# A change to a kernel

A Trainium2 kernel in Tile for eight cores. Each change is traced through the code before it is run; then its result is given, and at the end why.

## The inputs

From the reference program:

~~~python
kernel_name = 'mk_conv_preact_d2_conv_nchw512_r2_0f2770'
~~~

The reference program's inputs, by name, type and shape, before any split over the cores:

~~~text
x: bfloat16 [2, 256, 32, 32]
L0_conv_norm_w: bfloat16 [256]
L0_conv_norm_b: bfloat16 [256]
L0_conv_in_proj_w: bfloat16 [1024, 256]
L0_conv_conv_w: bfloat16 [512, 1, 4]
L0_conv_conv_b: bfloat16 [512]
L0_conv_x_proj_w: bfloat16 [48, 512]
L0_conv_dt_proj_w: bfloat16 [512, 16]
L0_conv_dt_proj_b: bfloat16 [512]
L0_conv_A_log: bfloat16 [512, 16]
L0_conv_D: bfloat16 [512]
L0_conv_out_proj_w: bfloat16 [256, 512]
L1_conv_qkv_w: bfloat16 [768, 256]
L1_conv_dw_w: bfloat16 [768, 1, 5, 5]
L1_conv_pw_w: bfloat16 [96, 8, 8]
L1_conv_proj_w: bfloat16 [256, 512]
L1_conv_bn_gamma: bfloat16 [256]
L1_conv_bn_beta: bfloat16 [256]
L1_conv_bn_mean: bfloat16 [256]
L1_conv_bn_var: bfloat16 [256]
~~~

## The kernel

This version passes the check below.

~~~python
import numpy as np
import ml_dtypes
import concourse.bass as bass
from concourse import mybir
from concourse.libnrt import PhysicalAddress, logical_to_physical_core_id
from concourse.replica_groups import get_dma_mask_from_physical
F32 = mybir.dt.float32
BF16 = mybir.dt.bfloat16
ACT = mybir.ActivationFunctionType
ALU = mybir.AluOpType
GROUP = ("core_b", "hbm")
TOKENS = 1024
FRONT = 512
SCAN = [(0, 512), (512, 384), (896, 128)]
BLOCKS = 16
SKEW = 6
DECAY = 2
POOL_PAIRS = [{1, 3}, {0, 2, 4}, {0, 1, 2, 3, 4}]
ENGINES = {mybir.EngineType.PE, mybir.EngineType.DVE, mybir.EngineType.Activation, mybir.EngineType.Pool}
def input_shard_spec():
    return {
        "x": ("core_a", None, None, None),
        "L0_conv_conv_w": (GROUP, None, None),
        "L0_conv_conv_b": (GROUP,),
        "L0_conv_x_proj_w": (None, GROUP),
        "L0_conv_dt_proj_w": (GROUP, None),
        "L0_conv_dt_proj_b": (GROUP,),
        "L0_conv_A_log": (GROUP, None),
        "L0_conv_D": (GROUP,),
        "L1_conv_qkv_w": (GROUP, None),
        "L1_conv_dw_w": (GROUP, None, None, None),
        "L1_conv_pw_w": (GROUP, None, None),
    }
def _tables():
    p = np.arange(128)
    ident = np.eye(128)
    gather = (np.arange(248)[None, :] == p[:, None] // 16 + 120).astype(np.float64)
    bd8 = (p[:, None] // 8 == p[None, :] // 8).astype(np.float64)
    hm = (p[:, None] // 8 == np.arange(16)[None, :]).astype(np.float64)
    center = np.concatenate([ident - 1 / 256, np.full((128, 128), -1 / 256)], axis=1)
    fold = (p[:, None] % 64 == np.arange(64)[None, :]).astype(np.float64)
    early = np.concatenate([ident, center, gather, bd8, hm, fold], axis=1).astype(ml_dtypes.bfloat16)
    k = np.arange(96)
    head, part, chan = k // 24, (k % 24) // 8, k % 8
    q = np.arange(128)
    late = []
    for m in range(2):
        for c in range(2):
            want = np.where(q < 64, *[(1, 2), (2, 0)][m])
            match = (4 * c + head[:, None] == (q[None, :] % 64) // 8) & (part[:, None] == want[None, :])
            late += [match, match & (chan[:, None] == q[None, :] % 8)]
    place = (head[:, None] == np.arange(32)[None, :] // 8) & (chan[:, None] == np.arange(32)[None, :] % 8)
    late = np.concatenate(late + [place], axis=1).astype(ml_dtypes.bfloat16)
    gm = (bd8 / 8192).astype(np.float32)
    rep = np.zeros((8, 128, 128))
    for core in range(8):
        mine = (p // 64 == core // 4)[:, None]
        rep[core] = mine * (p[:, None] % 16 == p[None, :] % 16)
    return early, late, gm, rep.astype(ml_dtypes.bfloat16)
def kernel(tc, ins, outs):
    nc = tc.nc
    early_np, late_np, gm_np, rep_np = _tables()
    tabs = {k: nc.inline_tensor(v, name=k + "_tab") for k, v in [("early", early_np), ("late", late_np), ("gm", gm_np), ("rep", rep_np)]}
    with (
        tc.sbuf_pool(name="per", bufs=1) as per,
        tc.sbuf_pool(name="work", bufs=2) as work,
        tc.psum_pool(name="ps", bufs=2) as psum,
    ):
        dtr = [per.tile([128, FRONT], mybir.dt.float32r, name=f"dtr{k}") for k in range(2)]
        bcr = [per.tile([128, 2 * FRONT], BF16, name=f"bcr{k}") for k in range(2)]
        last = len(SCAN) - 1
        yr = [per.tile([128, 8, n if k == last else n // 8], BF16, name=f"yr{k}") for k, (_, n) in enumerate(SCAN)]
        xs = [per.tile([128, 8, 2, n // 8], BF16, name=f"xs{k}") for k, (_, n) in enumerate(SCAN[:last])]
        x2g = [per.tile([128, 8, 2, 2, n // 8], BF16, name=f"x2g{k}") for k, (_, n) in enumerate(SCAN[:last])]
        stg = [per.tile([128, 8, 8], F32, name=f"stg{k}") for k in range(last)]
        x2r = per.tile([128, 8, 2, 128], BF16, name="x2r")
        attr = per.tile([128, 8, 128], BF16, name="attr")
        finr = per.tile([128, 2, 2, TOKENS], BF16, name="finr")
        landing = dict(dtr=dtr, bcr=bcr, yr=yr, xs=xs, x2g=x2g, stg=stg, x2r=x2r, attr=attr, finr=finr)
        received = [t[:] for t in dtr + bcr + yr + xs + x2g + stg + [x2r, attr, finr]]
        with tc.collective(replica_groups=[list(range(8))], shared_outs=received, sems=3 * len(SCAN) + 8) as cc:
            sems = list(cc.sems)
            def exchange(*pairs, **pattern):
                sem = sems.pop()
                inc = sum(cc.remote_dma_broadcast_einops(dst, src, remote_sem=sem, **pattern) for dst, src in pairs)
                cc.wait_inc(sem, inc, acquire=[dst for dst, _ in pairs])
            def collect(pieces):
                slots = [sems.pop() for _ in pieces]
                for arm in tc.SwitchCoreId([mybir.EngineType.Pool]):
                    first = arm.logical - arm.logical % 8
                    phys = [logical_to_physical_core_id(first + r, arm.node_id_4) for r in range(8)]
                    masks = [get_dma_mask_from_physical(p, phys[0]) for p in phys]
                    root = PhysicalAddress.from_phys(phys[0], node_id=arm.node_id_4)
                    me = arm.logical % 8
                    for (src, land), sem in zip(pieces, slots):
                        cc.remote_dma(land[:, 128 * me : 128 * me + 128], src, remote_sem=sem, pid=root.pnc, routing_id=root.rid, dma_engine_mask=masks[me])
                    if me == 0:
                        for (_, land), sem in zip(pieces, slots):
                            cc.wait_inc(sem, sum(m.bit_count() for m in masks), acquire=[land])
            with tc.manual_schedule(engines=ENGINES):
                _body(tc, nc, ins, outs[0], tabs, per, work, psum, exchange, collect, **landing)
def _body(tc, nc, ins, out, tabs, per, work, psum, exchange, collect, dtr, bcr, yr, xs, x2g, stg, x2r, attr, finr):
    V, S, G, T = nc.vector, nc.scalar, nc.gpsimd, nc.tensor
    def bank(tag, dtype=F32):
        width = 512 if dtype == F32 else 1024
        return psum.tile([128, width], dtype, name="b" + tag, tag=tag, bufs=1 if tag in "yz" else 2)
    xall = per.tile([128, 2, TOKENS], BF16, name="xall")
    xt = [xall[:, c, :] for c in range(2)]
    xsrc = ins["x"][0].rearrange("c h w -> c (h w)")
    nc.sync.dma_start(out=xt[0], in_=xsrc[0:128, :])
    S.dma_start(out=xt[1], in_=xsrc[128:256, :])
    early = per.tile([128, tabs["early"].shape[1]], BF16, name="early")
    nc.sync.dma_start(out=early[:], in_=tabs["early"][:, :])
    cuts = np.cumsum([0, 128, 256, 248, 128, 16, 64])
    ident, center, gath, bd8, hm, fold = [early[:, a:b] for a, b in zip(cuts[:-1], cuts[1:])]
    rows_a = per.tile([7, 128], BF16, name="rows_a")
    for k, name in enumerate(["norm_w", "norm_b"]):
        G.dma_start(out=rows_a[2 * k : 2 * k + 2, :], in_=ins["L0_conv_" + name][:].rearrange("(c p) -> c p", p=128))
    for k, name in enumerate(["conv_b", "dt_proj_b", "D"]):
        G.dma_start(out=rows_a[4 + k : 5 + k, :], in_=ins["L0_conv_" + name][:].unsqueeze(0))
    cw = per.tile([128, 4], BF16, name="cw")
    G.dma_start(out=cw[:], in_=ins["L0_conv_conv_w"][:, 0, :])
    gm = per.tile([128, 128], F32, name="gm")
    nc.sync.dma_start(out=gm[:], in_=tabs["gm"][:, :])
    pid = nc.sync.partition_id()
    wi = per.tile([128, 2, 256], BF16, name="wi")
    wi_src = ins["L0_conv_in_proj_w"][:, :].rearrange("(s q p) c -> q p s c", s=2, q=4)
    nc.sync.dma_start(out=wi[:], in_=wi_src[bass.ds(pid % 4, 1)].rearrange("a p s c -> (a p) s c"))
    wx = per.tile([48, 128], BF16, name="wx")
    nc.sync.dma_start(out=wx[:], in_=ins["L0_conv_x_proj_w"][:, :])
    rep = per.tile([128, 128], BF16, name="rep")
    nc.sync.dma_start(out=rep[:], in_=tabs["rep"][bass.ds(pid, 1), :, :].rearrange("a p c -> (a p) c"))
    wdt = per.tile([128, 16], BF16, name="wdt")
    nc.sync.dma_start(out=wdt[:], in_=ins["L0_conv_dt_proj_w"][:, :])
    alog = per.tile([16, 128], BF16, name="alog")
    nc.sync.dma_start(out=alog[:], in_=ins["L0_conv_A_log"][:, :].rearrange("(k d) n -> k (d n)", k=16))
    wo = per.tile([128, 2, 512], BF16, name="wo")
    nc.sync.dma_start(out=wo[:], in_=ins["L0_conv_out_proj_w"][:, :].rearrange("(c p) d -> p c d", p=128))
    late = per.tile([96, tabs["late"].shape[1]], BF16, name="late")
    nc.sync.dma_start(out=late[:], in_=tabs["late"][:, :])
    dwn = per.tile([96, 2, 25], BF16, name="dwn")
    pwn = per.tile([96, 2, 8], BF16, name="pwn")
    nc.sync.dma_start(out=dwn[:], in_=ins["L1_conv_dw_w"][:, 0, :, :].rearrange("(c p) a b -> p c (a b)", c=2))
    nc.sync.dma_start(out=pwn[:], in_=ins["L1_conv_pw_w"][:, :, :].rearrange("(c g) o i -> (g o) c i", c=2))
    wq = per.tile([96, 2, 256], BF16, name="wq")
    nc.sync.dma_start(out=wq[:], in_=ins["L1_conv_qkv_w"][:, :].rearrange("(c p) d -> p c d", p=96))
    rows_b = per.tile([8, 128], BF16, name="rows_b")
    for k, name in enumerate(["gamma", "beta", "mean", "var"]):
        nc.sync.dma_start(out=rows_b[2 * k : 2 * k + 2, :], in_=ins["L1_conv_bn_" + name][:].rearrange("(c p) -> c p", p=128))
    wp = per.tile([128, 2, 4, 2, 64], BF16, name="wp")
    for c in range(2):
        for g in range(2):
            nc.sync.dma_start(
                out=wp[:, c, :, 1 - g, :],
                in_=ins["L1_conv_proj_w"][128 * c : 128 * c + 128, 256 * g : 256 * g + 256].rearrange("p (j i) -> p j i", j=4))
    eps = per.tile([128, 1], F32, name="eps")
    V.memset(eps[:], 1e-5)
    tiny = per.tile([128, 1], F32, name="tiny")
    V.memset(tiny[:], 1e-15)
    half = per.tile([128, 8], F32, name="half")
    V.memset(half[:], -0.5)
    preload = per.tile([128, 1], F32, name="preload")
    euler = per.tile([128, 16], F32, name="euler")
    V.memset(euler[:], float(np.e))
    ones = per.tile([128, 1], BF16, name="ones")
    V.memset(ones[:], 1.0 / 256.0)
    minus = per.tile([128, 1], BF16, name="minus")
    V.memset(minus[:], -1.0 / 256.0)
    blank = per.tile([128, 512], BF16, name="blank")
    V.memset(blank[:], 0.0)
    xin = per.tile([128, TOKENS + 4], BF16, name="xin")
    V.memset(xin[:, 0:4], 0.0)
    warm = per.tile([128, 2], F32, name="warm")
    S.activation(warm[:, 0:1], eps[:], ACT.Abs_reciprocal_sqrt, bias=eps[:])
    grp, grp_v, grp_s, grp_g = [e.snap(e.partition_id() // 4) for e in [T, V, S, G]]
    def heat(n, tag="z", width=512):
        t = bank(tag)
        for _ in range(n):
            T.matmul(t[:, 0:width], blank[:, 0:128], blank[:, 0:width], start=True, stop=True)
    def put(t, views):
        col = 0
        for v in views:
            rows, width = v.shape[0], v.free_size()
            T.transpose(t[0:width, col : col + rows], v, ident[0:rows, 0:rows])
            col += rows
    def inverse_std(dst, low):
        S.activation(dst, low, ACT.Abs_reciprocal_sqrt, bias=eps[0 : low.shape[0], :], scale=-1.0)
    def group_sum(g, stats, first, final):
        T.matmul(g[:, 0:4], gm[:], stats, start=first, stop=final)
    def group_scale(g, name):
        low = per.tile([128, 2], F32, name=name + "v")
        mean = per.tile([128, 2], F32, name=name + "m")
        for c in range(2):
            V.tensor_scalar(low[:, c : c + 1], g[:, c : c + 1], g[:, c : c + 1], g[:, 2 + c : 3 + c], ALU.mult, ALU.subtract)
        scale = per.tile([128, 2], F32, name=name + "s")
        inverse_std(scale[:], low[:])
        V.tensor_copy(mean[:], g[:, 0:2])
        shift = per.tile([128, 2], F32, name=name + "t")
        return mean, scale, shift
    def group_shift(mean, scale, shift):
        V.scalar_tensor_tensor(shift[:], mean[:], -1.0, scale[:], ALU.mult, ALU.mult)
    def token_stats(src, sq, n):
        nb = n // 128
        st = bank("g")
        for w, pair in enumerate([src, sq]):
            for b in range(nb):
                for c in range(2):
                    T.matmul(st[:, nb * w + b : nb * w + b + 1], pair[c][:, 128 * b : 128 * b + 128], ones[:], start=(c == 0), stop=(c == 1))
        return st
    def token_scale(st, n, dst):
        m, nb = min(n, 128), max(n // 128, 1)
        var = work.tile([128, 4], F32, name="lnv")
        v = var[0:m, 0:nb]
        V.tensor_copy(v, st[0:m, 0:nb])
        yield
        V.tensor_tensor(v, v, v, ALU.mult)
        yield
        V.tensor_tensor(v, v, st[0:m, nb : 2 * nb], ALU.subtract)
        inverse_std(dst, v)
    def run(*steps):
        live = list(steps)
        while live:
            live = [g for g in live if next(g, live) is not live]
    def spread(cols, n):
        bc = bank("g")
        for b in range(n // 128):
            T.matmul(bc[:, 128 * b : 128 * b + 128], cols[:, b : b + 1].to_broadcast([128, 128]), ident, start=True, stop=True)
        return bc
    def centered(src, mats, n, tags):
        res = [bank(tag) for tag in tags]
        for o in range(2):
            for c in range(2):
                T.matmul(res[o][:, 0:n], mats(o, c), src[c], start=(c == 0), stop=(c == 1))
        return res
    img = [per.tile([128, 36, 36], BF16, name=f"img{m}") for m in range(2)]
    vT = per.tile([128, 8, 130], BF16, name="vT")
    taps = [per.tile([128, 25, 32], BF16, name=f"taps{m}") for m in range(2)]
    bnf = per.tile([128, 4, 2], F32, name="bnf")
    small = {}
    for m in range(2):
        flat = img[m][:].rearrange("p a b -> p (a b)")
        G.memset(flat[:, 0:74], 0.0)
        G.memset(flat[:, 70 : 70 + 36 * 33].rearrange("p (a b) -> p a b", b=36)[:, :, 0:4], 0.0)
        G.memset(flat[:, 36 * 34 - 2 :], 0.0)
    G.memset(vT[:, :, 128:130], 1.0)
    heat(7)
    xg = [per.tile([128, TOKENS], BF16, name=f"xg{c}") for c in range(2)]
    xc = per.tile([128, TOKENS], BF16, name="xc")
    sz = per.tile([128, TOKENS], BF16, name="sz")
    st1 = per.tile([128, 5], F32, name="st1")
    for c in range(2):
        V.tensor_scalar(xg[c][:], xt[c], 1.0, 0.0, ALU.mult, ALU.add, accum_out=st1[:, c : c + 1])
        part = slice(0, TOKENS if c == 0 else 704)
        S.activation((xc if c == 0 else sz)[:, part], xt[c][:, part], ACT.Square, accum_out=st1[:, 2 + c : 3 + c])
    half_x = xt[1][:, 704:]
    V.scalar_tensor_tensor(xin[:, 4 + 704 :], half_x, 1.0, half_x, ALU.mult, ALU.mult, accum_out=st1[:, 4:5])
    g = bank("g")
    group_sum(g, st1[:, 0:4], True, False)
    T.matmul(g[:, 3:4], gm[:], st1[:, 4:5], start=False, stop=True)
    m1, s1, _ = group_scale(g, "g1")
    heat(3)
    t = bank("y", BF16)
    put(t, [rows_a[:]])
    vec = per.tile([128, 7], F32, name="vec")
    vecb = per.tile([128, 7], BF16, name="vecb")
    S.copy(vecb[:], t[:, 0:7])
    S.copy(vec[:], t[:, 0:7])
    tw = bank("dt")
    for c in range(2):
        T.matmul(tw[:, 128 * c : 128 * c + 128], vecb[:, c : c + 1].to_broadcast([128, 128]), ident, start=True, stop=True)
    wrow = per.tile([128, 2, 128], BF16, name="wrow")
    S.copy(wrow[:].rearrange("p a b -> p (a b)"), tw[:, 0:256])
    cmat = per.tile([128, 2, 2, 128], BF16, name="cmat")
    for o in range(2):
        for c in range(2):
            G.tensor_tensor(cmat[:, o, c, :], wrow[:, o, :], center[:, 0:128] if o == c else center[:, 128:256], ALU.mult)
    wdr = per.tile([128, 8, 16], BF16, name="wdr")
    G.tensor_copy(wdr[:], wdt[:].unsqueeze(1).to_broadcast([128, 8, 16]))
    bounds = per.tile([128, 2, 2], F32, name="bounds")
    G.tensor_scalar(bounds[:, 0, :], vec[:, 2:4], -1.0, -10.0, ALU.mult, ALU.add)
    G.tensor_scalar(bounds[:, 1, :], vec[:, 2:4], -1.0, 10.0, ALU.mult, ALU.add)
    cdiag = per.tile([128, 5, 128], BF16, name="cdiag")
    cwf = per.tile([128, 4], F32, name="cwf")
    G.tensor_copy(cwf[:], cw[:])
    for k in range(4):
        G.tensor_scalar(cdiag[:, k, :], ident, cwf[:, k : k + 1], None, ALU.mult)
    bin_ = per.tile([128, 2], F32, name="bin")
    wxT = per.tile([128, 48], BF16, name="wxT")
    dtp = [per.tile([16, FRONT], mybir.dt.float32r, name=f"dtp{k}") for k in range(2)]
    bcp = [per.tile([16, 2, FRONT], BF16, name=f"bcp{k}") for k in range(2)]
    fr = [slice(FRONT * k, FRONT * k + FRONT) for k in range(2)]
    sq, pu, pz, st, bc, xl = {}, {}, {}, {}, {}, {}
    def apply_group(k):
        for c in range(2):
            V.tensor_scalar(xg[c][:, fr[k]], xt[c][:, fr[k]], m1[:, c : c + 1], s1[:, c : c + 1], ALU.subtract, ALU.mult)
        yield
        for c in range(2):
            V.tensor_scalar(xg[c][:, fr[k]], xg[c][:, fr[k]], 10.0, -10.0, ALU.min, ALU.max)
            yield
    def stats(k):
        st[k] = token_stats([xg[c][:, fr[k]] for c in range(2)], [q[:] for q in sq[k]], FRONT)
    def normalize(k):
        xl[k] = []
        for o in range(2):
            v = work.tile([128, FRONT], BF16, name=f"xl{o}")
            xl[k].append(v)
            V.tensor_tensor(v[:], pu[k][o][:], rrow[k][:], ALU.mult)
            yield
            V.tensor_scalar(v[:], v[:], bounds[:, 0, o : o + 1], bounds[:, 1, o : o + 1], ALU.max, ALU.min)
            yield
    rrow = {}
    def row(k):
        bc = spread(invb[k], FRONT)
        rrow[k] = work.tile([128, FRONT], BF16, name="rrow")
        S.copy(rrow[k][:], bc[:])
    def in_proj(k, s):
        for c in range(2):
            T.matmul(pz[k][s][:], wiT[:, 2 * s + c, :], xl[k][c][:], start=(c == 0), stop=(c == 1))
    def causal_conv(k, tag):
        pc = bank(tag)
        for j in range(4):
            T.matmul(pc[:], cdiag[:, j, :], xin[:, 1 + fr[k].start + j : 1 + fr[k].stop + j], start=(j == 0), stop=(j == 3))
        return pc
    def x_proj(k):
        pd = [bank(tag) for tag in "yzg"]
        for w in range(3):
            T.matmul(pd[w][0:16, :], wxT[:, 16 * w : 16 * w + 16], xc[:, fr[k]], start=True, stop=True)
        return pd
    def send_front(k):
        exchange((dtr[k][:], dtp[k][:]), repeat="R p f -> S (R p) f")
        exchange((bcr[k][:], bcp[k][:].rearrange("p a f -> p (a f)")), repeat="R p f -> S (R p) f")
    invb = [per.tile([128, 4], BF16, name=f"invb{k}") for k in range(2)]
    run(apply_group(0))
    sq[0] = [work.tile([128, FRONT], BF16, name="sq", bufs=4) for _ in range(2)]
    S.activation(sq[0][0][:], xg[0][:, fr[0]], ACT.Square)
    V.tensor_tensor(sq[0][1][:], xg[1][:, fr[0]], xg[1][:, fr[0]], ALU.mult)
    wiT = per.tile([128, 4, 128], BF16, name="wiT")
    t = bank("y", BF16)
    put(t, [wi[:, s, 128 * c : 128 * c + 128] for s in range(2) for c in range(2)])
    heat(3)
    stats(0)
    S.copy(wiT[:].rearrange("p a b -> p (a b)"), t[:, 0:512])
    pu[0] = centered([xg[c][:, fr[0]] for c in range(2)], lambda o, c: cmat[:, o, c, :], FRONT, ["dx", "dx"])
    run(apply_group(1), token_scale(st[0], FRONT, invb[0][:]))
    sq[1] = [work.tile([128, FRONT], BF16, name="sq", bufs=4) for _ in range(2)]
    for c in range(2):
        V.tensor_tensor(sq[1][c][:], xg[c][:, fr[1]], xg[c][:, fr[1]], ALU.mult)
    row(0)
    t = bank("y")
    for s in range(2):
        for c in range(2):
            T.matmul(t[:, s : s + 1], wiT[:, 2 * s + c, :], vecb[:, 2 + c : 3 + c], start=(c == 0), stop=(c == 1))
    V.tensor_copy(bin_[:], t[:, 0:2])
    t = bank("y", BF16)
    put(t, [wx[:]])
    V.tensor_copy(wxT[:], t[:, 0:48])
    stats(1)
    pu[1] = centered([xg[c][:, fr[1]] for c in range(2)], lambda o, c: cmat[:, o, c, :], FRONT, ["dt", "dt"])
    own = per.tile([128, 1], F32, name="own")
    V.tensor_reduce(own[:], rep[:, 0:16], mybir.AxisListType.X, ALU.add)
    t = bank("g", BF16)
    put(t, [wdr[:].rearrange("p a b -> p (a b)"), alog[:]])
    run(normalize(0), token_scale(st[1], FRONT, invb[1][:]))
    wdT = per.tile([128, 128], mybir.dt.float32r, name="wdT")
    V.tensor_scalar(wdT[:], t[:, 0:128], own[:], None, ALU.mult)
    nega = per.tile([128, 16], F32, name="nega")
    V.tensor_scalar(nega[:], t[:, 128:144], 82.5, None, ALU.min)
    G.tensor_tensor(nega[:], euler[:], nega[:], ALU.pow)
    G.tensor_scalar(nega[:], nega[:], -1.0, None, ALU.mult)
    sel = per.tile([128, 128, 16], BF16, name="sel")
    G.tensor_copy(sel[:], ident.unsqueeze(2).to_broadcast([128, 128, 16]))
    G.tensor_scalar(cdiag[:, 4, :], ident, vec[:, 6:7], None, ALU.mult)
    S.activation(warm[:, 1:2], invb[1][:, 0:1], ACT.Silu)
    heat(2)
    pz[0] = [bank("dx") for _ in range(2)]
    in_proj(0, 0)
    V.tensor_scalar(xin[:, 4 : 4 + FRONT], pz[0][0][:], bin_[:, 0:1], None, ALU.add)
    in_proj(0, 1)
    row(1)
    pc = causal_conv(0, "y")
    S.activation(xc[:, fr[0]], pc[:], ACT.Silu, bias=vec[:, 4:5])
    run(normalize(1))
    pz[1] = [bank("dt") for _ in range(2)]
    pd = x_proj(0)
    S.copy(dtp[0][:], pd[0][0:16, :])
    V.tensor_copy(bcp[0][:, 0, :], pd[1][0:16, :])
    S.copy(bcp[0][:, 1, :], pd[2][0:16, :])
    send_front(0)
    in_proj(1, 0)
    V.tensor_scalar(xin[:, 4 + FRONT : 4 + 2 * FRONT], pz[1][0][:], bin_[:, 0:1], None, ALU.add)
    in_proj(1, 1)
    for k in range(2):
        S.activation(sz[:, fr[k]], pz[k][1][:], ACT.Silu, bias=bin_[:, 1:2])
    masked = [per.tile([96, 2, 16, 8], BF16, name=f"pwm{m}") for m in range(2)]
    tap_lhs = [[late[:, 256 * (2 * m + c) : 256 * (2 * m + c) + 256] for c in range(2)] for m in range(2)]
    for m in range(2):
        for c in range(2):
            G.tensor_tensor(masked[m][:, c], pwn[:, c].unsqueeze(1).to_broadcast([96, 16, 8]), tap_lhs[m][c][:, 0:128].rearrange("p (a b) -> p a b", b=8), ALU.mult)
    pc = causal_conv(1, "z")
    S.activation(xc[:, fr[1]], pc[:], ACT.Silu, bias=vec[:, 4:5])
    S.activation(warm[:, 1:2], xc[:, TOKENS - 1 :], ACT.Softplus)
    for m in range(2):
        pt = bank("g")
        for c in range(2):
            T.matmul(pt[:, 0:32], masked[m][:, c].rearrange("p a b -> p (a b)"), late[:, 1024:1056], start=(c == 0), stop=(c == 1))
        for c in range(2):
            T.matmul(pt[:, 32:57], tap_lhs[m][c][:, 128:256], dwn[:, c, :], start=(c == 0), stop=(c == 1))
        small[m] = per.tile([128, 57], BF16, name=f"taps{m}s")
        V.tensor_copy(small[m][:], pt[:, 0:57])
    def make_taps(m):
        G.tensor_tensor(taps[m][:], small[m][:, 0:32].unsqueeze(1).to_broadcast([128, 25, 32]), small[m][:, 32:57].unsqueeze(2).to_broadcast([128, 25, 32]), ALU.mult)
    woT = per.tile([128, 4, 256], BF16, name="woT")
    wqT = per.tile([128, 2, 192], BF16, name="wqT")
    wqq = per.tile([128, 2, 128], BF16, name="wqq")
    wpT = per.tile([128, 4, 256], BF16, name="wpT")
    bns = per.tile([128, 2, 2], F32, name="bns")
    def late_weights():
        for dst, src in [(woT, lambda c, j: wo[:, c, 128 * j : 128 * j + 128]), (wpT, lambda c, j: wp[:, c, j].rearrange("p g i -> p (g i)"))]:
            for c in range(2):
                t = bank("g", BF16)
                put(t, [src(c, j) for j in range(4)])
                yield
                S.copy(dst[:, :, 128 * c : 128 * c + 128], t[:, 0:512].rearrange("p (j o) -> p j o", j=4))
        for c in range(2):
            t = bank("g", BF16)
            put(t, [wq[:, r, 128 * c : 128 * c + 128] for r in range(2)])
            yield
            src = t[:, 0:192].rearrange("p (h s i) -> p s h i", h=8, s=3)
            for s in range(2):
                S.copy(wqT[:, c, 64 * s : 64 * s + 64].rearrange("p (h i) -> p h i", h=8), src[:, s + 1])
                S.copy(wqq[:, c, 64 * s : 64 * s + 64].rearrange("p (h i) -> p h i", h=8), src[:, 2 - 2 * s])
        t = bank("g", BF16)
        put(t, [rows_b[:]])
        yield
        S.copy(bnf[:].rearrange("p a b -> p (a b)"), t[:, 0:8])
    dt = per.tile([128, TOKENS], BF16, name="dt")
    dtx = per.tile([128, TOKENS], BF16, name="dtx")
    brep = per.tile([128, TOKENS], BF16, name="brep")
    crep = per.tile([128, TOKENS], BF16, name="crep")
    def spread_bc(k):
        pr = [bank("g") for _ in range(2)]
        for w in range(2):
            T.matmul(pr[w][:], rep[:], bcr[k][:, w * FRONT : w * FRONT + FRONT], start=True, stop=True)
        return pr
    def steps_dt(k):
        pdt = bank("dt")
        T.matmul(pdt[:], wdT[:], dtr[k][:], start=True, stop=True)
        S.activation(dt[:, fr[k]], pdt[:], ACT.Softplus, bias=vec[:, 5:6])
    selw = sel[:].rearrange("p a b -> p (a b)")
    yg = per.tile([128, TOKENS], BF16, name="yg")
    x2 = per.tile([128, 2, TOKENS], BF16, name="x2")
    st2 = per.tile([128, len(SCAN), 4], F32, name="st2")
    oc = per.tile([128, 2, 128], BF16, name="oc")
    x2s = [per.tile([128, 2, 2, n // 8], BF16, name=f"x2s{k}") for k, (_, n) in enumerate(SCAN[:-1])]
    sts = [per.tile([128, 2, 4], F32, name=f"sts{k}") for k in range(len(SCAN) - 1)]
    last = len(SCAN) - 1
    def hold(n):
        for _ in range(1 if done_exp else 1 + n):
            yield
    def layer_tail(k):
        lo, n = SCAN[k]
        f = n // 8
        m = n if k == last else 2 * f
        po = bank("g")
        for c in range(2):
            for j in range(4):
                if k == last:
                    y = yr[k][:, bass.ds(grp * 4 + j, 1), :].rearrange("p a f -> p (a f)")
                else:
                    y = yr[k][:].rearrange("p (b j) f -> p b j f", b=2)[:, :, j, :]
                T.matmul(po[:, c * m : c * m + m], woT[:, j, 128 * c : 128 * c + 128], y, start=(j == 0), stop=(j == 3))
        yield from hold(1)
        V.tensor_scalar(oc[:, :, 0:m], po[:, 0 : 2 * m].rearrange("p (c f) -> p c f", c=2), 10.0, -10.0, ALU.min, ALU.max)
        yield from hold(3)
        q = work.tile([128, 2, 128], BF16, name="sq3")
        S.activation(q[:, :, 0:m], oc[:, :, 0:m], ACT.Square)
        yield
        st = bank("g")
        for w, (src, mean) in enumerate([(oc, ones), (oc, minus), (q, ones)]):
            for c in range(2):
                T.matmul(st[0:m, w : w + 1], src[:, c, 0:m], mean[:], start=(c == 0), stop=(c == 1))
        mid = bank("g")
        for o in range(2):
            for c in range(2):
                T.matmul(mid[:, o * m : o * m + m], center[:, 0:128] if o == c else center[:, 128:256], oc[:, c, 0:m], start=(c == 0), stop=(c == 1))
        yield from hold(1)
        inv = work.tile([128, 1], BF16, name="lni")
        var = work.tile([128, 1], F32, name="lnw")
        V.tensor_scalar(var[0:m, :], st[0:m, 0:1], st[0:m, 1:2], st[0:m, 2:3], ALU.mult, ALU.add)
        yield
        if done_exp:
            S.activation(inv[0:m, :], var[0:m, :], ACT.Abs_reciprocal_sqrt, bias=eps[0:m, :])
        else:
            V.tensor_scalar(var[0:m, :], var[0:m, :], 0.0, 1e-5, ALU.max, ALU.add)
            G.tensor_tensor(inv[0:m, :], var[0:m, :], half[0:m, 0:1], ALU.pow)
        yield from hold(3)
        bc = bank("g")
        T.matmul(bc[:, 0:m], inv[0:m, :].to_broadcast([m, 128]), ident[0:m, 0:m], start=True, stop=True)
        yield from hold(1)
        r = work.tile([128, 128], BF16, name="rrow2")
        S.copy(r[:, 0:m], bc[:, 0:m])
        if not done_exp:
            yield
        o2 = work.tile([128, 2, 128], BF16, name="o2")
        V.tensor_tensor(o2[:, :, 0:m], mid[:, 0 : 2 * m].rearrange("p (c f) -> p c f", c=2), r[:, 0:m].unsqueeze(1).to_broadcast([128, 2, m]), ALU.mult)
        if not done_exp:
            yield
        V.tensor_scalar(o2[:, :, 0:m], o2[:, :, 0:m], -10.0, None, ALU.max)
        pieces = []
        for c in range(2):
            if k == last:
                pieces.append((o2[:, c, 0:m], xt[c][:, lo : lo + n], x2[:, c, lo : lo + n], st2[:, k, c : c + 1], st2[:, k, 2 + c : 3 + c]))
            for b in range(2 if k < last else 0):
                pieces.append((o2[:, c, b * f : b * f + f], xs[k][:, 4 * b, c, :], x2s[k][:, b, c, :], sts[k][:, b, c : c + 1], sts[k][:, b, 2 + c : 3 + c]))
        for src, res, dst, acc, _ in pieces:
            V.scalar_tensor_tensor(dst, src, 10.0, res, ALU.min, ALU.add, accum_out=acc)
        yield "sums"
        yield from hold(2)
        for c, (_, _, dst, _, squares) in enumerate(pieces):
            q = work.tile([128, 128], BF16, name="sq2")
            if done_exp and (c or k < last):
                V.scalar_tensor_tensor(q[:, 0 : dst.free_size()], dst, 1.0, dst, ALU.mult, ALU.mult, accum_out=squares)
            else:
                S.activation(q[:, 0 : dst.free_size()], dst, ACT.Square, accum_out=squares)
        if k < last:
            flat = lambda t: t.rearrange("p b c f -> p (b c f)")
            exchange(
                (x2g[k][:].rearrange("p r b c f -> p r (b c f)"), flat(x2s[k][:])),
                (stg[k][:], sts[k][:].rearrange("p b x -> p (b x)")), repeat="R p f -> S p R f")
    def early_x2(k, g):
        return x2g[k][:, :, bass.ds(g, 1), :, :].rearrange("p r a c f -> p r (a c) f")
    blocks = [(k, i) for k in range(len(SCAN)) for i in range(BLOCKS)]
    pairs = {(k, j): per.tile([128, 2, SCAN[k][1]], BF16, name=f"h{k}_{j}") for k in range(2) for j in range(BLOCKS // 2)}
    for j in range(BLOCKS // 2):
        pairs[2, j] = pairs[0, j]
    hs = {(k, i): pairs[k, i // 2][:, i % 2, 0 : SCAN[k][1]] for k, i in blocks}
    py, left, aa, bs, us, ws = {}, {}, {}, {}, {}, {}
    spill = tc.dram_tile([128, TOKENS], BF16, name="spill")
    def spill_dtx(k):
        nc.sync.dma_start(out=spill[:, fr[k]], in_=dtx[:, fr[k]])
    def feed_b(k, i, direct=False):
        lo, n = SCAN[k]
        spread = k == 0 and i < 6
        pair = k, i - i % 2
        if i % 2 == 0:
            bs[pair] = work.tile([128, 2, 512], BF16, name="bb", bufs=SKEW // 2 + 2)
            if not direct:
                us[pair] = work.tile([128, 2, 512], BF16, name="u", bufs=3)
        b = bs[pair]
        if spread:
            p2 = bank("dx")
            T.matmul(p2[:, 0:n], selw[:, 128 * i : 128 * i + 128], dtx[:, lo : lo + n], start=True, stop=True)
            if direct:
                V.tensor_tensor(b[:, i % 2, 0:n], p2[:, 0:n], brep[:, lo : lo + n], ALU.mult)
                return
            S.copy(us[pair][:, i % 2, 0:n], p2[:, 0:n])
        else:
            nc.sync.dma_start(
                out=us[pair][:, i % 2, 0:n],
                in_=spill[8 * i : 8 * i + 8, lo : lo + n].unsqueeze(1).to_broadcast([8, 16, n]))
        if spread and i < 4:
            G.tensor_tensor(b[:, i % 2, 0:n], us[pair][:, i % 2, 0:n], brep[:, lo : lo + n], ALU.mult)
        elif i % 2:
            G.tensor_tensor(b[:, :, 0:n], us.pop(pair)[:, :, 0:n], brep[:, lo : lo + n].unsqueeze(1).to_broadcast([128, 2, n]), ALU.mult)
    def feed_a(k, i):
        lo, n = SCAN[k]
        p1 = bank("dt")
        T.matmul(p1[:, 0:n], selw[:, 128 * i : 128 * i + 128], dt[:, lo : lo + n], start=True, stop=True)
        a = work.tile([128, 512], F32, name="a", bufs=SKEW - DECAY + 2)
        S.activation(a[:, 0:n], p1[:, 0:n], ACT.Exp, scale=nega[:, i : i + 1])
        aa[k, i] = a
    def scan(k, i):
        n = SCAN[k][1]
        a, b = aa[k, i], bs[k, i - i % 2][:, i % 2, :]
        init = 0.0 if k == 0 else hs[k - 1, i][:, SCAN[k - 1][1] - 1 :]
        V.tensor_tensor_scan(hs[k, i], a[:, 0:n], b[:, 0:n], init, ALU.mult, ALU.add)
    def weigh(k, i):
        lo, n = SCAN[k]
        pool = i // 2 in POOL_PAIRS[k]
        w = work.tile([128, 2, 512], BF16, name="wg" if pool else "w", bufs=2 if pool else 3)
        (G if pool else V).tensor_tensor(w[:, :, 0:n], pairs[k, i // 2][:, :, 0:n], crep[:, lo : lo + n].unsqueeze(1).to_broadcast([128, 2, n]), ALU.mult)
        for q in range(2):
            ws[k, i - 1 + q] = w[:, q, 0:n]
    def gather(k, i):
        lo, n = SCAN[k]
        if k not in py:
            py[k] = bank("yz"[k % 2])
            left[k] = BLOCKS
            T.matmul(py[k][:, 0:n], cdiag[:, 4, :], xc[:, lo : lo + n], start=True, stop=False)
        left[k] -= 1
        T.matmul(py[k][:, 0:n], gath[:, 120 - 8 * i : 248 - 8 * i], ws.pop((k, i)), start=False, stop=(left[k] == 0))
    def gate(k):
        lo, n = SCAN[k]
        y = yg[:, lo : lo + n]
        V.tensor_tensor(y, py[k][:, 0:n], sz[:, lo : lo + n], ALU.mult)
        if k == last:
            exchange((yr[k][:], y), repeat="R p f -> S p R f")
        else:
            exchange((yr[k][:], y.rearrange("p (s f) -> p s f", s=8)), rearrange="R p S f -> S p R f")
    weights = late_weights()
    tails, due, done_exp = {}, {}, []
    make_taps(0)
    make_taps(1)
    steps_dt(0)
    pr = spread_bc(0)
    V.tensor_copy(brep[:, fr[0]], pr[0][:])
    S.activation(preload[:], brep[:, 0:1], ACT.Exp, scale=0.0)
    pd = x_proj(1)
    for i in range(DECAY):
        feed_a(0, i)
    V.tensor_tensor(dtx[:, fr[0]], dt[:, fr[0]], xc[:, fr[0]], ALU.mult)
    spill_dtx(0)
    feed_b(0, 0, True)
    V.tensor_copy(dtp[1][:], pd[0][0:16, :])
    feed_b(0, 1, True)
    V.tensor_copy(crep[:, fr[0]], pr[1][:])
    total = len(blocks) + SKEW + 1
    for step in range(total):
        at = lambda d: blocks[step - d] if 0 <= step - d < len(blocks) else None
        closing = at(SKEW + 1) and at(SKEW + 1)[1] == BLOCKS - 1
        if closing:
            for d in range(SKEW + 9, SKEW, -1):
                if at(d) in ws:
                    gather(*at(d))
        if at(0):
            if step >= 2:
                feed_b(*at(0))
        if at(DECAY) and step >= 2 * DECAY:
            feed_a(*at(DECAY))
            if at(DECAY) == blocks[-1]:
                S.activation(warm[:, 0:1], aa[blocks[-1]][:, 0:1], ACT.Abs_reciprocal_sqrt, bias=eps[:])
                done_exp.append(True)
        if at(SKEW):
            scan(*at(SKEW))
        if at(SKEW + 1) and at(SKEW + 1)[1] % 2 and at(SKEW + 1)[1] < BLOCKS - 1:
            weigh(*at(SKEW + 1))
        if at(SKEW) and at(SKEW)[1] == BLOCKS - 1:
            weigh(*at(SKEW))
        if at(SKEW) and at(SKEW)[1] == BLOCKS - 1:
            for d in range(SKEW + 8, SKEW + 1, -1):
                if at(d) in ws:
                    gather(*at(d))
                    if at(d)[0] < last:
                        heat(1, "dx")
        elif not closing:
            for d in [SKEW + 7, SKEW + 4]:
                if at(d) in ws and (at(d)[1] // 2 in POOL_PAIRS[at(d)[0]]) == (d == SKEW + 7):
                    gather(*at(d))
        if closing and at(SKEW + 1)[0] == last:
            gate(last)
        if at(SKEW + 2) and at(SKEW + 2)[0] < last and at(SKEW + 2)[1] == BLOCKS - 1:
            k = at(SKEW + 2)[0]
            gate(k)
            tails[k], due[k] = layer_tail(k), step + [5, 5][k]
        if step == 5:
            S.copy(bcp[1][:, 0, :], pd[1][0:16, :])
        if step == 6:
            S.copy(bcp[1][:, 1, :], pd[2][0:16, :])
            send_front(1)
        if step == 5:
            exchange(*[(xs[k][:], xall[:, :, lo : lo + n].rearrange("p c (s f) -> p c s f", s=8)) for k, (lo, n) in enumerate(SCAN[:-1])], rearrange="R p c S f -> S p R c f")
        if step == 10:
            pr = spread_bc(1)
            S.copy(brep[:, fr[1]], pr[0][:])
            S.copy(crep[:, fr[1]], pr[1][:])
        if step == 13:
            steps_dt(1)
        if step == 15:
            V.tensor_tensor(dtx[:, fr[1]], dt[:, fr[1]], xc[:, fr[1]], ALU.mult)
            spill_dtx(1)
        if step > 16:
            next(weights, None)
        if at(SKEW) and at(SKEW)[0] > 0:
            heat(1, "dx", [0, 512, 384][at(SKEW)[0]])
        for k in tails:
            if due[k] <= step < total - 2:
                next(tails[k], None)
                if k == 0:
                    next(tails[k], None)
    for _ in weights:
        pass
    for k in range(last - 1):
        run(tails[k])
    first, final = tails[last - 1], layer_tail(last)
    while next(first) != "sums":
        pass
    heat(3, "y")
    next(final)
    heat(3, "y")
    next(final)
    run(first)
    for _ in range(2):
        next(final)
    heat(2, "y")
    for _ in range(3):
        next(final)
    for k in range(last):
        V.tensor_reduce(st2[:, k, :], stg[k][:, :, bass.ds(grp_v * 4, 4)].rearrange("p r x -> p x r"), mybir.AxisListType.X, ALU.add)
    while next(final) != "sums":
        pass
    g2 = bank("dx")
    for k in range(last):
        group_sum(g2, st2[:, k, :], k == 0, False)
    heat(5, "y")
    run(final)
    group_sum(g2, st2[:, last, :], False, True)
    G.tensor_scalar(bns[:, 0, :], bnf[:, 3, :], 1e-5, None, ALU.add)
    G.tensor_tensor(bns[:, 0, :], bns[:, 0, :], half[:, 0:2], ALU.pow)
    G.tensor_tensor(bns[:, 0, :], bns[:, 0, :], bnf[:, 0, :], ALU.mult)
    G.tensor_tensor(bns[:, 1, :], bnf[:, 2, :], bns[:, 0, :], ALU.mult)
    G.tensor_tensor(bns[:, 1, :], bnf[:, 1, :], bns[:, 1, :], ALU.subtract)
    for k in range(last):
        lo, n = SCAN[k]
        for c in range(2):
            G.tensor_copy(x2[:, c, lo : lo + n].rearrange("p (r f) -> p r f", r=8), early_x2(k, grp_g)[:, :, c, :])
    exchange((x2r[:], x2[:].rearrange("p c (s f) -> p c s f", s=8)), rearrange="R p c S f -> S p R c f")
    m2, s2, t2 = group_scale(g2, "g2")
    heat(6, "dt")
    xn = xg
    qall = dtx
    kT = per.tile([128, 8, 128], BF16, name="kT")
    def scale_group(k):
        lo, n = SCAN[k]
        for c in range(2):
            dst = xn[c][:, lo : lo + n]
            src = x2[:, c, lo : lo + n]
            if k < last:
                dst, src = dst.rearrange("p (r f) -> p r f", r=8), early_x2(k, grp_v)[:, :, c, :]
            V.tensor_scalar(dst, src, m2[:, c : c + 1], s2[:, c : c + 1], ALU.subtract, ALU.mult)
    def project(m, k, tag):
        pq = bank(tag)
        for c in range(2):
            T.matmul(pq[:], (wqT, wqq)[m][:, c, 0:128], xn[c][:, 512 * k : 512 * k + 512], start=(c == 0), stop=(c == 1))
        dst = img[m][:, 2 + 16 * k : 18 + 16 * k, 2:34]
        src = pq[:].rearrange("p (a b) -> p a b", a=16)
        if k > m:
            V.tensor_copy(dst, src)
        else:
            S.copy(dst, src)
        return pq
    def conv(image, banks, split=1):
        stride = 2 * split
        for step in range(-(-25 // stride)):
            for r, m in image.items():
                for c in range(4):
                    tap = stride * step + 2 * (r // 2) * (split - 1) + c // 2
                    if tap >= 25:
                        continue
                    dy, dx = divmod(tap, 5)
                    y0 = 16 * (c % 2) + dy
                    T.matmul(
                        banks[r][32 * c : 32 * c + 32, :].rearrange("p (a b) -> p a b", a=16),
                        taps[m][32 * r : 32 * r + 32, tap, :],
                        img[m][32 * r : 32 * r + 32, y0 : y0 + 16, dx : dx + 32],
                        start=(step == 0), stop=(tap + stride >= 25), tile_position=(32 * r, 32 * c),
                    )
    def evacuate(banks, name, spare=()):
        parts = []
        for r, b in enumerate(banks):
            part = spare[r] if r < len(spare) else per.tile([128, 512], BF16, name=f"part{name}{r}")
            if r % 2:
                S.copy(part[:], b[:])
            else:
                V.tensor_copy(part[:], b[:])
            parts.append(part)
        return parts
    def turn(parts, tag):
        pk = bank(tag)
        for r in range(2):
            for b in range(4):
                col = 128 * b + 64 * r
                for w in range(r, len(parts), 2):
                    T.matmul(pk[:, col : col + 64], parts[w][:, 128 * b : 128 * b + 128], fold, start=(w == r), stop=(w + 2 >= len(parts)))
        return pk[:].rearrange("p (b r z i) -> p z b r i", b=4, r=2, z=2)
    def lanes(t, z):
        return t[:, 4 * z : 4 * z + 4, 0:64].rearrange("p b (r i) -> p b r i", r=2)
    def agg_query(k):
        pa = bank("dt")
        for r in range(2):
            T.matmul(pa[32 * r : 32 * r + 32, :], fold[:, 32 * k : 32 * k + 32], pq[r][:], start=True, stop=True, tile_position=(0, 32 * r))
        S.activation(qall[0:64, 512 * k : 512 * k + 512], pa[0:64, :], ACT.Relu)
    scale_group(0)
    project(0, 0, "dx")
    own_q = [project(1, 0, "y")]
    for k in range(1, len(SCAN)):
        scale_group(k)
    project(0, 1, "dx")
    own_q.append(project(1, 1, "z"))
    for k in range(2):
        pk = bank("g")
        for b in range(4):
            for c in range(2):
                T.matmul(pk[:, 128 * b : 128 * b + 128], xn[c][:, 128 * (4 * k + b) : 128 * (4 * k + b) + 128], wqT[:, c, 0:128], start=(c == 0), stop=(c == 1))
        pv = pk[:].rearrange("p (b c) -> p b c", b=4)
        V.tensor_scalar(kT[:, 4 * k : 4 * k + 4, 64:128], pv[:, :, 0:64], 0.0, None, ALU.max)
        S.copy(vT[:, 4 * k : 4 * k + 4, 64:128], pv[:, :, 64:128])
    for k in range(2):
        S.activation(qall[64:128, 512 * k : 512 * k + 512], own_q[k][64:128, :], ACT.Relu)
    V.memset(finr[:].bitcast(F32), 0.0)
    bx = [bank(tag) for tag in ["dx", "dx", "dt", "dt"]]
    conv({0: 0, 1: 0, 2: 1, 3: 1}, bx)
    pk_ = evacuate(bx[0:2], "k")
    pq = evacuate(bx[2:4], "q")
    bv = [bank(tag) for tag in ["g", "g", "y", "z"]]
    conv({0: 1, 1: 1, 2: 0, 3: 0}, bv, split=2)
    pv_ = evacuate(bv, "v", [t[:, fr[k]] for t in (sz, yg) for k in range(2)])
    pv = turn(pk_, "dx")
    for z in range(2):
        V.tensor_scalar(lanes(kT, z), pv[:, z], 0.0, None, ALU.max)
    for k in range(2):
        agg_query(k)
    pv = turn(pv_, "y")
    pks = bank("z")
    for b in range(8):
        T.matmul(pks[:, 0:2], kT[:, b, :], vT[:, b, 128:130], start=(b == 0), stop=(b == 7))
    ks = per.tile([128, 1], F32, name="ks")
    V.tensor_copy(ks[:], pks[:, 0:1])
    ksm = per.tile([128, 128], BF16, name="ksm")
    V.tensor_scalar(ksm[:], bd8, ks[:], None, ALU.mult)
    S.copy(lanes(vT, 0), pv[:, 0])
    V.tensor_copy(lanes(vT, 1), pv[:, 1])
    att = xc
    pden, pn, root = [bank("dx") for _ in range(2)], [], []
    T.matmul(pden[0][:], ksm[:], qall[:, 0:512], start=True, stop=True)
    pvk = bank("z")
    for b in range(8):
        T.matmul(pvk[:, 0:128], kT[:, b, :], vT[:, b, 0:128], start=(b == 0), stop=(b == 7))
    T.matmul(pden[1][:], ksm[:], qall[:, 512:1024], start=True, stop=True)
    vk = per.tile([128, 128], BF16, name="vk")
    V.tensor_tensor(vk[:], pvk[:, 0:128], bd8, ALU.mult)
    for k in range(2):
        pn.append(bank("dt"))
        T.matmul(pn[k][:], vk[:], qall[:, 512 * k : 512 * k + 512], start=True, stop=True)
    for k in range(2):
        root.append(work.tile([128, 512], F32, name="root"))
        S.activation(root[k][:], pden[k][:], ACT.Abs_reciprocal_sqrt, bias=tiny[:])
    V.tensor_tensor(root[0][:], root[0][:], root[0][:], ALU.mult)
    S.activation(root[1][:], root[1][:], ACT.Square)
    for k in range(2):
        V.tensor_tensor(att[:, 512 * k : 512 * k + 512], pn[k][:], root[k][:], ALU.mult)
    xb = per.tile([128, 2, 2, 128], BF16, name="xb")
    exchange((attr[:], att[:].rearrange("p (s f) -> p s f", s=8)), rearrange="R p S f -> S p R f")
    for b in range(2):
        for c in range(2):
            V.tensor_scalar(xb[:, b, c, :], x2r[:, 4 * b, c, :], bns[:, 1, c : c + 1], None, ALU.add)
    heat(8, "dx")
    fin = per.tile([128, 2, 2, 128], BF16, name="fin")
    for b in range(2):
        for c in range(2):
            pf = bank("g" if b == 0 else "yz"[c])
            for j in range(4):
                T.matmul(pf[:, 0:128], wpT[:, j, 128 * c : 128 * c + 128], attr[:, 4 * b + j, :], start=(j == 0), stop=(j == 3))
            V.scalar_tensor_tensor(fin[:, b, c, :], pf[:, 0:128], bns[:, 0, c : c + 1], xb[:, b, c, :], ALU.mult, ALU.add)
    collect([(fin[:, b, c, :], finr[:, b, c, :]) for b in range(2) for c in range(2)])
    for b in range(2):
        for c in range(2):
            nc.sync.dma_start(out=out[b, 128 * c : 128 * c + 128].rearrange("c h w -> c (h w)"), in_=finr[:, b, c, :])
~~~

## The check

Each version is built for the chip and then run in the instruction-level simulator with its race detector on. The run must end, and the outputs must be finite and agree with the reference within bounds. A version can fail by a data race, a semaphore race, a deadlock, NaN or inf, wrong values, a read of memory that it has not written, or a refusal by the build. The simulator fills memory that was never written with NaN and refuses most reads of bytes that still belong to an earlier tile. Tile gives a tile its slot at its first write; tiles of one tag take their slots in the order in which the code first writes them, while other ready work may be reordered; a deadlock over slots is found when the kernel is built.

## Change 1, to the kernel above

~~~diff
--- before.py
+++ after.py
@@ -109,6 +109,8 @@
     xsrc = ins["x"][0].rearrange("c h w -> c (h w)")
     nc.sync.dma_start(out=xt[0], in_=xsrc[0:128, :])
     S.dma_start(out=xt[1], in_=xsrc[128:256, :])
+    gm = per.tile([128, 128], F32, name="gm")
+    nc.sync.dma_start(out=gm[:], in_=tabs["gm"][:, :])
     early = per.tile([128, tabs["early"].shape[1]], BF16, name="early")
     nc.sync.dma_start(out=early[:], in_=tabs["early"][:, :])
     cuts = np.cumsum([0, 128, 256, 248, 128, 16, 64])
@@ -120,8 +122,6 @@
         G.dma_start(out=rows_a[4 + k : 5 + k, :], in_=ins["L0_conv_" + name][:].unsqueeze(0))
     cw = per.tile([128, 4], BF16, name="cw")
     G.dma_start(out=cw[:], in_=ins["L0_conv_conv_w"][:, 0, :])
-    gm = per.tile([128, 128], F32, name="gm")
-    nc.sync.dma_start(out=gm[:], in_=tabs["gm"][:, :])
     pid = nc.sync.partition_id()
     wi = per.tile([128, 2, 256], BF16, name="wi")
     wi_src = ins["L0_conv_in_proj_w"][:, :].rearrange("(s q p) c -> q p s c", s=2, q=4)
@@ -227,11 +227,11 @@
             T.matmul(bc[:, 128 * b : 128 * b + 128], cols[:, b : b + 1].to_broadcast([128, 128]), ident, start=True, stop=True)
         return bc
     def centered(src, mats, n, tags):
-        res = [bank(tag) for tag in tags]
-        for o in range(2):
+        for o, tag in enumerate(tags):
+            res = bank(tag)
             for c in range(2):
-                T.matmul(res[o][:, 0:n], mats(o, c), src[c], start=(c == 0), stop=(c == 1))
-        return res
+                T.matmul(res[:, 0:n], mats(o, c), src[c], start=(c == 0), stop=(c == 1))
+            yield res
     img = [per.tile([128, 36, 36], BF16, name=f"img{m}") for m in range(2)]
     vT = per.tile([128, 8, 130], BF16, name="vT")
     taps = [per.tile([128, 25, 32], BF16, name=f"taps{m}") for m in range(2)]
@@ -271,9 +271,11 @@
     wrow = per.tile([128, 2, 128], BF16, name="wrow")
     S.copy(wrow[:].rearrange("p a b -> p (a b)"), tw[:, 0:256])
     cmat = per.tile([128, 2, 2, 128], BF16, name="cmat")
-    for o in range(2):
-        for c in range(2):
-            G.tensor_tensor(cmat[:, o, c, :], wrow[:, o, :], center[:, 0:128] if o == c else center[:, 128:256], ALU.mult)
+    def make_cmat(e, o):
+        for c in range(2):
+            e.tensor_tensor(cmat[:, o, c, :], wrow[:, o, :], center[:, 0:128] if o == c else center[:, 128:256], ALU.mult)
+            yield
+    run(make_cmat(G, 0))
     wdr = per.tile([128, 8, 16], BF16, name="wdr")
     G.tensor_copy(wdr[:], wdt[:].unsqueeze(1).to_broadcast([128, 8, 16]))
     bounds = per.tile([128, 2, 2], F32, name="bounds")
@@ -306,7 +308,8 @@
             xl[k].append(v)
             V.tensor_tensor(v[:], pu[k][o][:], rrow[k][:], ALU.mult)
             yield
-            V.tensor_scalar(v[:], v[:], bounds[:, 0, o : o + 1], bounds[:, 1, o : o + 1], ALU.max, ALU.min)
+        for o in range(2):
+            V.tensor_scalar(xl[k][o][:], xl[k][o][:], bounds[:, 0, o : o + 1], bounds[:, 1, o : o + 1], ALU.max, ALU.min)
             yield
     rrow = {}
     def row(k):
@@ -339,28 +342,37 @@
     put(t, [wi[:, s, 128 * c : 128 * c + 128] for s in range(2) for c in range(2)])
     heat(3)
     stats(0)
-    S.copy(wiT[:].rearrange("p a b -> p (a b)"), t[:, 0:512])
-    pu[0] = centered([xg[c][:, fr[0]] for c in range(2)], lambda o, c: cmat[:, o, c, :], FRONT, ["dx", "dx"])
-    run(apply_group(1), token_scale(st[0], FRONT, invb[0][:]))
+    halves = centered([xg[c][:, fr[0]] for c in range(2)], lambda o, c: cmat[:, o, c, :], FRONT, ["dx", "dx"])
+    pu[0] = [next(halves)]
+    mid = [work.tile([128, FRONT], BF16, name=f"mid{o}", bufs=1) for o in range(2)]
+    S.copy(mid[0][:], pu[0][0][:])
+    group = apply_group(1)
+    next(group)
+    run(token_scale(st[0], FRONT, invb[0][:]), make_cmat(V, 1))
+    pu[0].append(next(halves))
+    run(group)
+    S.copy(mid[1][:], pu[0][1][:])
+    pu[0] = mid
     sq[1] = [work.tile([128, FRONT], BF16, name="sq", bufs=4) for _ in range(2)]
     for c in range(2):
         V.tensor_tensor(sq[1][c][:], xg[c][:, fr[1]], xg[c][:, fr[1]], ALU.mult)
     row(0)
+    S.copy(wiT[:].rearrange("p a b -> p (a b)"), t[:, 0:512])
+    stats(1)
+    t = bank("z", BF16)
+    put(t, [wx[:]])
+    V.tensor_copy(wxT[:], t[:, 0:48])
+    pu[1] = list(centered([xg[c][:, fr[1]] for c in range(2)], lambda o, c: cmat[:, o, c, :], FRONT, ["dt", "dt"]))
+    run(normalize(0), token_scale(st[1], FRONT, invb[1][:]))
     t = bank("y")
     for s in range(2):
         for c in range(2):
             T.matmul(t[:, s : s + 1], wiT[:, 2 * s + c, :], vecb[:, 2 + c : 3 + c], start=(c == 0), stop=(c == 1))
     V.tensor_copy(bin_[:], t[:, 0:2])
-    t = bank("y", BF16)
-    put(t, [wx[:]])
-    V.tensor_copy(wxT[:], t[:, 0:48])
-    stats(1)
-    pu[1] = centered([xg[c][:, fr[1]] for c in range(2)], lambda o, c: cmat[:, o, c, :], FRONT, ["dt", "dt"])
     own = per.tile([128, 1], F32, name="own")
     V.tensor_reduce(own[:], rep[:, 0:16], mybir.AxisListType.X, ALU.add)
     t = bank("g", BF16)
     put(t, [wdr[:].rearrange("p a b -> p (a b)"), alog[:]])
-    run(normalize(0), token_scale(st[1], FRONT, invb[1][:]))
     wdT = per.tile([128, 128], mybir.dt.float32r, name="wdT")
     V.tensor_scalar(wdT[:], t[:, 0:128], own[:], None, ALU.mult)
     nega = per.tile([128, 16], F32, name="nega")
@@ -370,13 +382,12 @@
     sel = per.tile([128, 128, 16], BF16, name="sel")
     G.tensor_copy(sel[:], ident.unsqueeze(2).to_broadcast([128, 128, 16]))
     G.tensor_scalar(cdiag[:, 4, :], ident, vec[:, 6:7], None, ALU.mult)
-    S.activation(warm[:, 1:2], invb[1][:, 0:1], ACT.Silu)
-    heat(2)
     pz[0] = [bank("dx") for _ in range(2)]
     in_proj(0, 0)
     V.tensor_scalar(xin[:, 4 : 4 + FRONT], pz[0][0][:], bin_[:, 0:1], None, ALU.add)
+    row(1)
+    S.activation(warm[:, 1:2], rrow[1][:, 0:1], ACT.Silu)
     in_proj(0, 1)
-    row(1)
     pc = causal_conv(0, "y")
     S.activation(xc[:, fr[0]], pc[:], ACT.Silu, bias=vec[:, 4:5])
     run(normalize(1))
@@ -399,6 +410,10 @@
     pc = causal_conv(1, "z")
     S.activation(xc[:, fr[1]], pc[:], ACT.Silu, bias=vec[:, 4:5])
     S.activation(warm[:, 1:2], xc[:, TOKENS - 1 :], ACT.Softplus)
+    pd = x_proj(1)
+    V.tensor_copy(dtp[1][:], pd[0][0:16, :])
+    for w in range(2):
+        V.tensor_copy(bcp[1][:, w, :], pd[1 + w][0:16, :])
     for m in range(2):
         pt = bank("g")
         for c in range(2):
@@ -600,20 +615,19 @@
     weights = late_weights()
     tails, due, done_exp = {}, {}, []
     make_taps(0)
+    send_front(1)
     make_taps(1)
     steps_dt(0)
     pr = spread_bc(0)
     V.tensor_copy(brep[:, fr[0]], pr[0][:])
     S.activation(preload[:], brep[:, 0:1], ACT.Exp, scale=0.0)
-    pd = x_proj(1)
     for i in range(DECAY):
         feed_a(0, i)
     V.tensor_tensor(dtx[:, fr[0]], dt[:, fr[0]], xc[:, fr[0]], ALU.mult)
     spill_dtx(0)
-    feed_b(0, 0, True)
-    V.tensor_copy(dtp[1][:], pd[0][0:16, :])
-    feed_b(0, 1, True)
     V.tensor_copy(crep[:, fr[0]], pr[1][:])
+    for i in range(2):
+        feed_b(0, i, True)
     total = len(blocks) + SKEW + 1
     for step in range(total):
         at = lambda d: blocks[step - d] if 0 <= step - d < len(blocks) else None
@@ -652,11 +666,6 @@
             k = at(SKEW + 2)[0]
             gate(k)
             tails[k], due[k] = layer_tail(k), step + [5, 5][k]
-        if step == 5:
-            S.copy(bcp[1][:, 0, :], pd[1][0:16, :])
-        if step == 6:
-            S.copy(bcp[1][:, 1, :], pd[2][0:16, :])
-            send_front(1)
         if step == 5:
             exchange(*[(xs[k][:], xall[:, :, lo : lo + n].rearrange("p c (s f) -> p c s f", s=8)) for k, (lo, n) in enumerate(SCAN[:-1])], rearrange="R p c S f -> S p R c f")
         if step == 10:
~~~

### Trace

1. The diff, in order.
- The `gm` tile and its load on `nc.sync` move up, ahead of `early`.
- `centered` becomes a generator that yields one bank per output half.
- `cmat` is built by `make_cmat(e, o)`: half 0 on Pool, half 1 later on Vector.
- `normalize` does both multiplies, then both clamps.
- Front section: new tiles `mid0` and `mid1` (BF16, bufs=1, in `work`) take copies of `pu[0]`; `apply_group(1)` is split; the `wiT` copy moves after `row(0)`; the `wx` transpose moves to tag "z"; `stats(1)`, `pu[1]`, `normalize(0)` and `bin_` are reordered.
- The Silu preload now reads `rrow[1]`, `row(1)` moves before `in_proj(0, 1)`, and `heat(2)` goes.
- `x_proj(1)` and the copies to `dtp[1]` and `bcp[1]` move before the `pt` loop, all on Vector.
- `send_front(1)` moves between the two `make_taps`; `crep` is copied before both direct `feed_b`; the step 5 and 6 copies go.

2. `gm`: its first reader is `group_sum`, well below the load under either placement. The tile is allocated once, and nothing else writes it. Closed.

3. Generators. Does `next(halves)` use a half of `cmat` before it is written? The first call emits o=0, c=0 and 1, reading `cmat[:, 0, c, :]`, which `run(make_cmat(G, 0))` has emitted. It stops at `yield res`. Then `run(token_scale(...), make_cmat(V, 1))` emits `cmat[:, 1, 0, :]` and `cmat[:, 1, 1, :]` on Vector. Only then does `pu[0].append(next(halves))` emit o=1. `run` keeps a generator while `next(g, live) is not live`; a yielded None keeps it, and exhaustion drops it, so both c trips run. `list(centered(...))` for `pu[1]` runs when all four blocks exist. The Vector operands are BF16 in SBUF starting at partition 0, so the quadrant warning about two SBUF inputs is not met.

4. Split group. `next(group)` emits both subtract-multiplies on `fr[1]`; `run(group)` emits the two min/max clamps. `sq[1]` and `stats(1)` come after. The second `next(halves)` reads only `fr[0]`, columns 0 to 511, so the clamps on 512 to 1023 do not touch it.

5. Late `wiT` copy: is `t` still the same tile? Between `put(t, [wi...])` and `S.copy(wiT...)` there is no assignment to `_body`'s `t`; `heat` has its own local. `wiT` is first read by the `bin_` matmuls, below the copy.

6. Slots under fixed engine order (`manual_schedule`). In straight code, a deadlock over slots needs a first write of a new tile emitted before, or by the same instruction as, the last access of a tile whose slot it must take.
- "y", one slot: rows_a (read by `vec`), `wi` (read by the `wiT` copy), `bin_` matmul (read by the V copy), `causal_conv(0)` (read by Silu), `pd[0]` of front 0, then `pd[0]` of `x_proj(1)`, then `py[0]`. Each read precedes the next write.
- "z", one slot: heat, `wx` (read into `wxT`), `pd[1]` of front 0, `causal_conv(1)` (read by Silu), `pd[1]` of `x_proj(1)`, then `py[1]`. The removed `heat(2)` only takes a user away.
- "g", two slots: statistics, st0, bc0, st1, wdr/alog, bc1, `pd[2]`, `pd[2]`, pt, pt, two `pr`. When bc1 is written, st1 has been read by `token_scale` and the wdr tile by `wdT` and `nega`, all emitted above.
- "dx": `pu[0]` is read by the two `mid` copies before `pz[0]`; `pz[0][1]` is read by the `sz` loop before `feed_b(0, 0, True)`.
- "dt": `tw`, two `pu[1]`, read in `normalize(1)` before `in_proj(1, 0)`; the `sz` loop precedes `steps_dt(0)`.
No tag has a forward access.

7. Cross-engine cycle in the front? ScalarE waits at `S.copy(mid[1])` for `pu[0][1]`, which needs PE, which needs Vector's `cmat` half. Vector's items before it need `st[0]` and `wrow`, both emitted earlier. The scale `invb[0]` is emitted on ScalarE before `mid[1]`. Every edge points back in the text, so no cycle forms.

8. Space, in bytes per partition with 32-byte padding. Landing tiles sum to 37,632; constants and weights from `xall` to `wp` bring 53,696; through `warm`, 57,088; images, `vT`, `taps`, `bnf` and group scalars, 67,840; front tiles through `cwf`, 79,264; through `sel`, 93,376; through `bns`, 100,064; scan tiles through `sts`, 115,936; `pairs` 28,672 gives 144,608; `kT`, four parts, `ks`, `ksm`, `vk`, `xb`, `fin` give 153,344. `work` before the change: 56,512, chiefly bb 10,240, a 12,288, u 6,144, w and wg 10,240, xl 4,096, sq 4,096, root 4,096. That is 209,856. The two `mid` tiles add 2,048, giving 211,904. The Trainium skill's SBUF page leaves about 208 KiB, about 212,800, so about 900 bytes stay free on the printed allocations.

9. `mid` itself: `S.copy` reads fp32 PSUM and writes BF16 SBUF, which ScalarE may do. `normalize(0)` reads `pu[k][o][:]`, now `mid[o]`, 512 columns, and both copies are emitted first. The inner `mid = bank("g")` of `layer_tail` is that function's own local. The extra rounding is one BF16 step on a value whose product was already rounded to BF16, a small relative error.

10. `normalize` order: `xl[k]` has two entries before the second loop indexes it. Each clamp still uses bounds column o. `xl0` and `xl1` have two slots for k=0 and 1.

11. `row(1)` and the preload: `invb[1]` comes from `token_scale(st[1])`, finished in the `run` above; `row(1)` writes `rrow[1]`, then `warm` reads its first column. `normalize(1)` follows. `rrow` has two slots and two tiles.

12. `x_proj(1)`: it reads `xc[:, fr[1]]`, emitted by the Silu two lines above. `dtp[1]`, `bcp[1][:, 0, :]` and `bcp[1][:, 1, :]` are each written once, from `pd[0]`, `pd[1]`, `pd[2]`. Does `send_front(1)` read an unwritten source? All three copies are emitted before it, and both landings, `dtr[1]` and `bcr[1]`, are first read at steps 13 and 10, after the acquiring waits.

13. Semaphores: `exchange` pops a fresh semaphore per call. `send_front(1)` now pops before the `xs` exchange instead of after it, alike on all eight cores, and the number of calls is unchanged. If the wait holds Pool before `make_taps(1)`, the awaited data depends on nothing below that line on any core. No cycle arises there either.

14. `feed_b(0, 0, True)` and `(0, 1)` write both halves of `bs[0, 0]` from two "dx" banks, reading `dtx` and `brep`, both emitted above; step 0 and 1 skip `feed_b`. The `crep` copy frees `pr[1]` earlier, which only helps.

15. Forecast: no step leaves a fault. The riskiest new access is the second centred half, read through a suspended generator; the `run(..., make_cmat(V, 1))` line before `pu[0].append(next(halves))` closes it. The residual doubt is the thin SBUF margin and the added rounding. A pass is expected.

Verdict before the run: it passes the check (chance of passing: 87 in 100).

### Result

The version passed the check.

## Why change 1 passed

A near version read memory that it had not written, or went out of bounds:

~~~text
concourse.bass_interp.WorkerFailure: Worker process crashed during simulation: 1 (exit code 1), 2 (exit code 1), 3 (exit code 1), 4 (exit code 1), 5 (exit code 1), 6 (exit code 1), 7 (exit code 1), 8 (exit code 1)
Worker 1 raised RuntimeError: Attempt to read data for sbuf tensor cmat_255 (id: 66) accessed memory that's uninitialized
(The other workers' errors are in this exception's `raised`, and on stderr.)
~~~

From that version to this one:

~~~diff
--- before.py
+++ after.py
@@ -228,9 +228,9 @@
         return bc
     def centered(src, mats, n, tags):
-        res = [bank(tag) for tag in tags]
-        for o in range(2):
+        for o, tag in enumerate(tags):
+            res = bank(tag)
             for c in range(2):
-                T.matmul(res[o][:, 0:n], mats(o, c), src[c], start=(c == 0), stop=(c == 1))
-        return res
+                T.matmul(res[:, 0:n], mats(o, c), src[c], start=(c == 0), stop=(c == 1))
+            yield res
     img = [per.tile([128, 36, 36], BF16, name=f"img{m}") for m in range(2)]
     vT = per.tile([128, 8, 130], BF16, name="vT")
@@ -343,5 +343,6 @@
     heat(3)
     stats(0)
-    pu[0] = centered([xg[c][:, fr[0]] for c in range(2)], lambda o, c: cmat[:, o, c, :], FRONT, ["dx", "dx"])
+    halves = centered([xg[c][:, fr[0]] for c in range(2)], lambda o, c: cmat[:, o, c, :], FRONT, ["dx", "dx"])
+    pu[0] = [next(halves)]
     mid = [work.tile([128, FRONT], BF16, name=f"mid{o}", bufs=1) for o in range(2)]
     S.copy(mid[0][:], pu[0][0][:])
@@ -349,4 +350,5 @@
     next(group)
     run(token_scale(st[0], FRONT, invb[0][:]), make_cmat(V, 1))
+    pu[0].append(next(halves))
     run(group)
     S.copy(mid[1][:], pu[0][1][:])
@@ -361,5 +363,5 @@
     put(t, [wx[:]])
     V.tensor_copy(wxT[:], t[:, 0:48])
-    pu[1] = centered([xg[c][:, fr[1]] for c in range(2)], lambda o, c: cmat[:, o, c, :], FRONT, ["dt", "dt"])
+    pu[1] = list(centered([xg[c][:, fr[1]] for c in range(2)], lambda o, c: cmat[:, o, c, :], FRONT, ["dt", "dt"]))
     run(normalize(0), token_scale(st[1], FRONT, invb[1][:]))
     t = bank("y")
~~~

The place most exposed is the second centred half of `pu[0]`. `make_cmat(G, 0)` writes only `cmat[:, 0, ...]`; the other two blocks are written by `make_cmat(V, 1)`, emitted after the first half's matmuls. Tile takes dependencies from the order in which the code emits accesses, so a matmul emitted before a write cannot wait for it.

In the near version `centered` was an ordinary function: its call emitted all four matmuls at once, the o=1 pair reading `cmat[:, 1, c, :]` before `run(token_scale(...), make_cmat(V, 1))`. The message names exactly that tile: "sbuf tensor cmat_255 ... accessed memory that's uninitialized". It does not name the instruction, but only the matmuls of `centered` read `cmat`: half 0 was already written, and the matmuls of `pu[1]` come after both writes, so the reader is the o=1 pair of `pu[0]`.

Here `centered` stops at `yield res`. `pu[0] = [next(halves)]` emits o=0 only, and `pu[0].append(next(halves))` stands after the `run` that writes half 1, so the matmuls get a true read-after-write dependency. `pu[1]`, taken with `list(...)`, comes later still. The deciding rule comes from the code and the message: in straight-line code such as this, the bytes of a tile that a matmul reads must be written by an instruction emitted before it.

On a chip. No chip run of this version is shown, and a pass in the simulator leaves that open.

The trace in hindsight. The forecast was right, and step 3 decided it: it asked whether `next(halves)` reads a half of `cmat` before it is written and closed it with the suspended generator, the point at which the near version failed. Step 15 named the same access as riskiest.

Step 13's "If the wait holds Pool" is a condition, not a claim; `cc.wait_inc` by default holds no engine, so that case does not arise.

The pass settles the doubts over space and the added BF16 rounding in `mid`: the build accepted the space and the values stayed within bounds. How much space is free was not printed by any run.

To carry over. When a tile's writes are split and part is moved after a call that reads it, check which matmuls that call emits at once: a generator emits only up to its `yield`, an ordinary function emits them all.
